# A change to a kernel

A Trainium2 kernel in raw Bass. Each change is traced through the code before it is run; then its result is given, and at the end why.

## The inputs

From the reference program:

~~~python
kernel_name = 'mk_seq_preln_d1_jaxref_r8_9dc5e4'
~~~

The reference program's inputs, by name, type and shape:

~~~text
L0_attn_x: float32 [4, 1024, 128]
L0_attn_Wq: float32 [1024, 128]
L0_attn_Wk: float32 [1024, 128]
L0_attn_Wv: float32 [1024, 128]
L0_attn_Wo: float32 [128, 1024]
L0_attn_bo: float32 [128]
L0_ffn_w_gate: float32 [352, 128]
L0_ffn_w_up: float32 [352, 128]
L0_ffn_w_down: float32 [128, 352]
~~~

## The kernel

This version passes the check below. Parts that the changes do not touch are left out, as marked.

~~~python
import math
from contextlib import ExitStack
import concourse.bass as bass
from concourse import mybir
F32 = mybir.dt.float32
F32R = mybir.dt.float32r
BF16 = mybir.dt.bfloat16
F16 = mybir.dt.float16
U32 = mybir.dt.uint32
ALU = mybir.AluOpType
ACT = mybir.ActivationFunctionType
AX = mybir.AxisListType
P = 128
B, N, DIM = 4, 1024, 128
HEADS, DH = 16, 64
FF = 352
PAIRS = HEADS // 2
NPAIR = B * PAIRS
TILES = B * N // P
TB = N // P
HALF = N // 2
JT = N // P
IT = HALF // P
SLOTS = JT
QB = 16
FFC = [(0, 128), (128, 128), (256, 96)]
SCALE = float(DH) ** -0.5
LN_EPS = 1e-5
SM_EPS = 1e-10
LIFT = 64.0
EPS_LIFTED = SM_EPS * math.exp(SCALE * LIFT)
VC = 2 * DH + 1
OT = 256
LOW_POOL = 6
MAGIC_HALF = 1.5 * 2.0 ** 22
EXPONENT = 0x7F800000
JOBS = [("q0", 0, (0, 1), (0, 2), (0, 2)), ("m", 1, (0, 1), (0, 2), None), ("q1", 1, (0, 3), (0, 4), (0, 4)),
        ("k0", 0, (0, 5), (0, 6), (0, 6)), ("t0", 0, (0, 7), (1, 0), None), ("m", 0, (1, 1), (1, 2), None),
        ("k1", 1, (1, 1), (1, 2), (1, 2)), ("o0", 0, (1, 3), None, (1, 4)), ("t1", 1, (1, 5), (1, 6), None),
        ("h", 0, (1, 7), (2, 0), None), ("w2", 0, (1, 7), (2, 0), None), ("o1", 1, (1, 7), None, (2, 0)),
        ("m", 1, (2, 1), (2, 2), None), ("d", 1, (2, 3), None, (2, 4)), ("w0", 1, (2, 3), (2, 4), None),
        ("v0", 0, (2, 3), (2, 4), (2, 4)), ("x", 0, (2, 7), (3, 0), None), ("n0", 0, (2, 7), (3, 0), (3, 0)),
        ("w1", 0, (2, 7), (3, 0), None), ("v1", 1, (2, 7), (3, 0), (3, 0)), ("g", 0, (3, 1), (3, 2), (3, 2)),
        ("u", 1, (3, 1), None, (3, 2)), ("m", 1, (3, 3), (3, 4), None), ("n1", 0, (3, 3), (3, 4), (3, 4))]
ON_PE, ON_ACT, ON_DVE = 2, 3, 4
AT_H = ((3, 4), (0, 0), (1, 0), (1, 2))
AT_ROOT, AT_STATS, AT_X = (2, 0), (2, 0), ((2, 2), (2, 4), (2, 6), (2, 6))
AT_LN_STATS, AT_LN_MEAN, AT_LN = ((1, 0), (1, 4)), (1, 6), ((2, 2), (2, 4))
AT_W = ((1, 0), (1, 4), (1, 6), (1, 6))
W_QUANT = ((3, AT_W), (3, AT_X), (4, AT_W))
FIRST_FFN = PAIRS + 1
EARLY = (B - 1) * TB
def wait(eng, sem, n):
    if isinstance(n, int) and n <= 0:
        return
    eng.wait_ge(sem, n)
def flags(r):
    first = FIRST_FFN
    return 2 <= r <= NPAIR + 1, 1 <= r <= NPAIR, r < NPAIR, first <= r < first + EARLY, first < r <= first + EARLY
def runs(r, n):
    prev, cur, nxt, ffn_x, ffn_h = flags(r)
    name = JOBS[n][0][0]
    if name in "qkv":
        return nxt
    if name in "to":
        return prev
    if name in "xgu":
        return ffn_x
    if name in "hd":
        return ffn_h
    if name == "n":
        return r < B - 1
    if name == "w":
        return r == W_QUANT[int(JOBS[n][0][1])][0]
    return cur if JOBS[n][ON_PE][0] < 3 else nxt
def job_before(r, n):
    for back in range(2):
        if r - back < 0:
            return None
        for m in reversed(range(n if back == 0 else len(JOBS))):
            if JOBS[m][1] == JOBS[n][1] and runs(r - back, m):
                return m, back
    return None
def job_ready(g, r, n):
    def of(r, last=len(JOBS)):
        return sum(1 for m in range(last) if JOBS[m][1] == JOBS[n][1] and runs(r, m))
    return sum(of(a) for a in range(r)) + of(r) * (g - r) + of(r, n + 1)
def jobs_at(engine, r, k, s):
    return [n for n, job in enumerate(JOBS) if job[engine] == (k, s) and runs(r, n)]
def build(nc, x, wq, wk, wv, wo, bo, w_gate, w_up, w_down, out):
    with ExitStack() as ctx:
        def sb(name, shape, dt=F32):
            return ctx.enter_context(nc.sbuf_tensor(name, shape, dt))
        def psum(name, shape):
            return ctx.enter_context(nc.psum_tensor(name, shape, F32))
        def sem(name):
            return ctx.enter_context(nc.semaphore(name))
        ident = sb("ident", [P, P])
        x2 = sb("x2", [P, B, TB, DIM])
        xT = [sb(f"xT_{part}", [P, B, N], F16) for part in ("high", "low")]
        xn = sb("xn", [P, TB, DIM])
        bo_b = sb("bo_b", [P, DIM])
        eps = sb("ln_eps", [P, TB])
        half = sb("minus_half", [P, TB])
        var_eps = sb("var_eps", [P, TB])
        stats = sb("stats", [P, TB, 6])
        mv = sb("mv", [P, TB, 2])
        rstd = sb("rstd", [P, TB])
        q_hl = [sb(f"q_hl{n}", [P, N], F32R) for n in range(4)]
        q_hm = [sb(f"q_hm{n}", [DH + 2, N], F32R) for n in range(4)]
        k_hh = [sb(f"k_hh{n}", [P, N], F32R) for n in range(4)]
        k_l1 = [sb(f"k_l1{n}", [DH + 2, N], F32R) for n in range(4)]
        w_scale = sb("w_scale", [P, 3, PAIRS])
        pair_scale = sb("pair_scale", [P, 2])
        w_inv = sb("w_inv", [P, 3, PAIRS])
        wT = [sb(f"wT_{part}", [P, 3, PAIRS, P], F16) for part in ("high", "low")]
        wo_s = sb("wo_s", [P, PAIRS, DIM])
        v = [sb(f"v{n}", [P, JT, 2, VC + 1], F16) for n in range(2)]
        probs = [sb(f"probs{n}", [P, JT, HALF]) for n in range(2)]
        p_low = [sb(f"p_low{n}", [P, JT, HALF], F16) for n in range(2)]
        w_raw = probs[0][:, 0:6, :].rearrange("p a (b d) -> p (a b) d", d=DIM).rearrange("p (m a) d -> p m a d", m=3)
        negm = [sb(f"negm{n}", [P, IT]) for n in range(2)]
        mhl = sb("mhl", [P, 2, IT])
        m_row = [sb(f"m_row{n}", [2 * IT, P]) for n in range(2)]
        den = sb("den", [P, 2, 2])
        rden = sb("rden", [P, 2, 2])
        oscl = [sb(f"oscl{n}", [P, 2, 2 * DH]) for n in range(2)]
        o_n = [sb(f"o_n{n}", [P, TB, 2 * DH]) for n in range(2)]
        oT = sb("oT", [P, N])
        st = [psum(f"st{n}", [P, HALF]) for n in range(2)]
        sm = psum("sm", [P, 2, 512])
        ob = [psum(f"ob{n}", [P, 512]) for n in range(2)]
        mb = [psum(f"mb{n}", [P, 512]) for n in range(2)]
        s_x = [sem(f"x_loaded{b}") for b in range(B)]
        s_c = sem("consts_loaded")
        s_id = sem("ident_made")
        s_hf = sem("ln_consts_made")
        s_wl = [sem(f"{w}_loaded") for w in ("wq", "wk", "wv", "wo")]
        s_vs = sem("w_scale_step")
        s_ws = [sem(f"{w}_scaled") for w in ("wq", "wk", "wv", "wo")]
        s_ps = sem("pair_scale_made")
        s_wt = sem("w_turned")
        s_wh = sem("wT_high_made")
        s_we = sem("wT_low_made")
        s_init = sem("ones_made")
        s_dl = sem("ln_step")
        s_rs = sem("rstd_step")
        s_xn = sem("xn_made")
        s_xt = sem("xn_turned")
        s_xh = sem("xT_high_made")
        s_xe = sem("xT_low_made")
        s_hi = sem("hi_made")
        s_lo = sem("lo_made")
        s_dq = sem("q_hi_doubled")
        s_dk = sem("k_hi_doubled")
        s_vh = sem("v_high_made")
        s_ob = sem("o_taken")
        s_v = sem("v_made")
        s_lp = sem("p_low_by_pool")
        s_ld = sem("p_low_by_dve")
        s_st = sem("scores_t_ready")
        s_ex = sem("exp_done")
        s_sm = sem("scores_ready")
        s_mx = sem("max_taken")
        s_nm = sem("negmax_step")
        s_mr = sem("max_row_made")
        s_md = [sem(f"max_rows_placed{n}") for n in range(2)]
        s_pv = sem("pv_done")
        s_on = sem("o_normalised")
        s_nr = sem("norm_step")
        s_ot = sem("oT_made")
        s_x2 = sem("x2_added")
        s_bo = sem("bias_added")
        mb_ready = [sem(f"mb_ready{n}") for n in range(2)]
        s_out = sem("out_written")
        ffn = Ffn(nc, sb, sem, st, [sm[:, n, :] for n in range(2)], ob, mb, probs, xn,
                  (stats, mv, var_eps, rstd), (eps, half))
        def output_of(g, q, k, bank):
            back = 1 if bank == 0 else 2
            pq, pk = (q, k - back) if k >= back else (1 - q, k + 4 - back)
            return 2 * (4 * (g - 1) + k - back) + bank, pq, pk // 2, (pk % 2) * IT + 2 * bank
        def taken(m, g):
            name, unit = JOBS[m][0], JOBS[m][ON_PE][0]
            c = int(name[1:] or 0)
            if name[0] in "qk":
                return s_lo, 8 * g + (0 if name[0] == "q" else 4) + 2 * c + 2
            if name[0] == "v":
                return s_v, 2 * g + c + 1
            if name[0] == "t":
                return s_ot, 2 * (g - 2) + c + 1
            if name[0] == "o":
                return s_x2, 2 * (g - 2) + c + 1
            if name[0] == "n":
                return s_xe, 2 * (g + 1) + c + 1
            if name[0] == "w":
                return ffn.s_we, c + 1
            if name in ffn.taken:
                return ffn.taken[name], g - FIRST_FFN + (name in "xgu")
            return s_mr, 4 * (g - 1) + unit + 2
        def scale_of(name, h):
            m = "qk".index(name[0])
            return pair_scale[h * DH:(h + 1) * DH, m:m + 1]
        def low_part(eng, b, j, n):
            p = probs[b][:, j:j + n, :].rearrange("p j i -> p (j i)")
            return eng.tensor_tensor(p_low[b][:, j:j + n, :].rearrange("p j i -> p (j i)"), p,
                                     p.bitcast(BF16)[:, 1::2], ALU.subtract)
        def scale_w(eng, m):
            eng.tensor_tensor(w_raw[:, m, :, :], w_raw[:, m, :, :],
                              w_inv[:, m, :].unsqueeze(2).to_broadcast([P, PAIRS, DIM]), ALU.mult).then_inc(s_ws[m], 1)
        x_t = x.rearrange("b (t p) d -> p b t d", p=P)
        out_t = out.rearrange("b (t p) d -> p (b t) d", p=P)
        block = ctx.enter_context(nc.Block())
        def rounds(eng, body):
            def alone(r):
                body(r, r, (r + 1) % 2)
            for r in range(5):
                alone(r)
            with eng.Fori(2, FIRST_FFN // 2) as i:
                body(2 * i + 1, 5, 0)
                body(2 * i + 2, 6, 1)
            for r in range(FIRST_FFN, FIRST_FFN + 2):
                alone(r)
            with eng.Fori(FIRST_FFN // 2 + 1, NPAIR // 2 - 1) as i:
                body(2 * i + 1, FIRST_FFN + 2, 0)
                body(2 * i + 2, FIRST_FFN + 3, 1)
            for r in range(NPAIR - 1, NPAIR + 2):
                alone(r)
        @block.sync
        def _(sp):
            sp.dma_start(x2[:, 0, :, :], x_t[:, 0, :, :]).then_inc(s_x[0], 16)
            for m, w in enumerate((wq, wk, wv)):
                sp.dma_start(w_raw[:, m, :, :], w.rearrange("(a p) d -> p a d", p=P)).then_inc(s_wl[m], 16)
            sp.dma_start(bo_b[:, :], bo.partition_broadcast(P)).then_inc(s_c, 16)
            sp.dma_start(wo_s[:, :, :], wo.rearrange("a p d -> p a d")).then_inc(s_wl[3], 16)
# ... lines 235 to 237 left out
            def round_(g, r, q):
                prev, cur, nxt, ffn_x, ffn_h = flags(r)
                def place_max(k):
                    head, half = (k + 1) // 2 % 2, (k + 1) % 2
                    n, u = 2 * (q if k < 3 else 1 - q) + head, (k + 1) % 2
                    wait(sp, s_mr, 4 * (g - 1) + k + 2)
                    for part in range(2):
                        sp.dma_start(q_hm[n][DH + part:DH + part + 1, half * HALF:(half + 1) * HALF].bitcast(F32)
                                     .rearrange("a (t i) -> a t i", t=IT), m_row[u][part * IT:(part + 1) * IT, :]
                                     ).then_inc(s_md[u], 16)
                if cur:
                    place_max(0)
                if nxt:
                    n = 2 * (1 - q)
                    wait(sp, s_hi, 8 * g + 4)
                    for h in range(2):
                        sp.dma_start(q_hm[n + h][0:DH, :].bitcast(F32), q_hl[n + h][0:DH, :].bitcast(F32)).then_inc(s_dq, 16)
                if cur:
                    place_max(1)
                if nxt:
                    wait(sp, s_hi, 8 * g + 8)
                    for h in range(2):
                        sp.dma_start(k_hh[n + h][DH:P, :].bitcast(F32), k_hh[n + h][0:DH, :].bitcast(F32)).then_inc(s_dk, 16)
                if cur:
                    place_max(2)
                if ffn_h:
# ... lines 264 to 269 left out
        def _(pool):
# ... lines 271 to 278 left out
            def root(b):
                pool.wait_ge(s_dl, 3 * b + 3)
                pool.tensor_tensor(var_eps[:, :], mv[:, :, 1], eps[:, :], ALU.add).then_inc(s_rs, 1)
                pool.wait_ge(s_rs, 2 * b + 1)
                pool.tensor_tensor(rstd[:, :], var_eps[:, :], half[:, :], ALU.pow).then_inc(s_rs, 1)
            def bias(b):
                pool.wait_ge(s_xn, 2 * (b + 1))
                pool.tensor_tensor(x2[:, b, :, :], x2[:, b, :, :],
                                   bo_b[:, :].unsqueeze(1).to_broadcast([P, TB, DIM]), ALU.add).then_inc(s_bo, 1)
# ... lines 288 to 295 left out
            def round_(g, r, q):
                prev, cur, nxt, ffn_x, ffn_h = flags(r)
                for k in range(4):
                    for s in range(SLOTS):
                        if cur and s % 2 and s < LOW_POOL:
                            wait(pool, s_ex, 32 * (g - 1) + 8 * k + s + 1)
                            low_part(pool, k % 2, s - 1, 2).then_inc(s_lp, 1)
                        if s == 2 and (prev if k < 2 else cur):
                            join(g, q, k, 1)
                        if s == 6 and (prev if k < 1 else cur):
                            join(g, q, k, 0)
                        if ffn_x and (k, s) == AT_ROOT:
# ... lines 308 to 312 left out
            def join(g, q, k, bank):
                at, pq, head, t = output_of(g, q, k, bank)
                o = oscl[bank][:, :, :]
                wait(pool, s_ob, at + 1)
                pool.tensor_tensor(o_n[pq][:, t:t + 2, head * DH:(head + 1) * DH], o[:, :, 0:DH],
                                   o[:, :, DH:2 * DH], ALU.add).then_inc(s_on, 1)
# ... lines 319 to 321 left out
        def _(pe):
            pe.wait_ge(s_id, 2)
            def turn_x(bank, b, c):
                pe.wait_ge(s_xn, 2 * b + c + 1)
                for t in range(4):
                    last = pe.transpose(bank[:, t * P:(t + 1) * P], xn[:, 4 * c + t, :], ident[:, :])
                return last
# ... lines 329 to 341 left out
            def of_pair(w, m, g):
                return w[:, m, bass.ds(g % PAIRS, 1), :].rearrange("p a n -> p (a n)")
            def of_batch(x, g, at, n):
                return x[:, bass.ds(g // PAIRS, 1), at:at + n].rearrange("p a n -> p (a n)")
# ... lines 346 to 381 left out
            def round_(g, r, q):
                prev, cur, nxt, ffn_x, ffn_h = flags(r)
                for k in range(4):
                    head, half = k // 2, k % 2
                    unit = 4 * (g - 1) + k
                    def scores(s):
                        n = 2 * q + 1 if k < 2 else 2 * (1 - q)
                        if k == 2 and s == 0:
                            wait(pe, s_lo, 8 * (g + 1))
                            wait(pe, s_dk, 32 * (g + 1))
                        if s % 2 == 0:
                            wait(pe, s_mx, 4 * (unit + 2) + s // 2)
                        t = half * IT + s // 2
                        pe.matmul(sm[:, s % 2, :], q_hl[n][:, t * P:(t + 1) * P],
                                  k_hh[n][:, (s % 2) * 512:(s % 2 + 1) * 512], start=True, stop=True
                                  ).then_inc(s_sm, 1)
                    for s in range(SLOTS):
                        slot = 8 * k + s
                        has_max = cur if k < 2 else nxt
                        if has_max and s % 2:
                            scores(s)
                        if cur:
                            n = 2 * q + head
                            if slot == 0:
# ... lines 406 to 411 left out
                            pe.matmul(st[s % 2][:, :], k_l1[n][:, s * P:(s + 1) * P],
                                      q_hm[n][:, half * HALF:(half + 1) * HALF], start=False, stop=True
                                      ).then_inc(s_st, 1)
                        if prev if k == 0 else cur:
                            pq, ph = (1 - q, 1) if k == 0 else (q, (k - 1) // 2)
                            bank, low, t = s // 4, s // 2 % 2, 2 * (s // 4) + s % 2
                            if s % 4 == 0:
                                wait(pe, s_ob, 2 * (unit - 1) + bank - 1)
                            if k == 1 and s == 0:
                                wait(pe, s_v, 2 * g)
                            for j in range(JT):
                                if s == 0 and j == 0:
                                    wait(pe, s_ex, 8 * unit - 1)
                                if s == 0 and j == JT - 1:
                                    wait(pe, s_ex, 8 * unit)
                                if s == 2 and j == 0:
                                    wait(pe, s_lp, LOW_POOL // 2 * unit)
                                if s == 2 and j == LOW_POOL:
                                    wait(pe, s_ld, (JT - LOW_POOL) * unit)
                                if low:
                                    p = p_low[1 - k % 2][:, j, t * P:(t + 1) * P]
# ... lines 433 to 435 left out
                                last = pe.matmul(ob[bank][:, o:o + VC], p, v[pq][:, j, ph, 0:VC],
                                                 start=(j == 0 and s % 4 == 0), stop=(j == JT - 1 and low == 1),
                                                 skip_group_check=True)
                            if s % 4 == 3:
# ... lines 440 to 442 left out
                        for n in jobs_at(ON_PE, r, k, s):
                            job(JOBS[n][0], g, r, q, n)
                if r == B - 2:
                    pe.wait_ge(s_xe, 2 * B)
                if r == W_QUANT[2][0]:
                    pe.wait_ge(ffn.s_we, 3)
            rounds(pe, round_)
            ffn.tensor(pe, ident)
        @block.scalar
        def _(act):
            def high_x(b, c, bank):
                nc.scalar.activation(xT[0][:, b, c * HALF:(c + 1) * HALF], bank[:, :], ACT.Copy).then_inc(s_xh, 1)
            for c in range(2):
                act.wait_ge(s_xt, c + 1)
                high_x(0, c, mb[c])
            act.wait_ge(s_vs, 6)
            for a in range(PAIRS):
                last = nc.scalar.activation(w_raw[:, 1, a, :], w_raw[:, 1, a, :], ACT.Copy, scale=w_inv[:, 1, a:a + 1])
            last.then_inc(s_ws[1], 1)
            for n in range(6):
                act.wait_ge(s_wt, n + 1)
                nc.scalar.activation(wT[0][:, n // 2, n % 2 * 4:n % 2 * 4 + 4, :].rearrange("p a n -> p (a n)"),
                                     (st + ob + mb)[n][:, :], ACT.Copy).then_inc(s_wh, 1)
            def take(name, g, r, q, m):
                bank, c = mb[JOBS[m][1]], int(name[1:] or 0)
                cols = slice(c * HALF, (c + 1) * HALF)
                ready = job_ready(g, r, m)
                if name[0] in "qk":
                    if name == "q0":
                        wait(act, s_ps, g + 1)
                    wait(act, mb_ready[JOBS[m][1]], ready)
                    for h in range(2):
                        dst = (q_hl if name[0] == "q" else k_hh)[2 * (1 - q) + h]
                        nc.scalar.activation(dst[0:DH, cols], bank[h * DH:(h + 1) * DH, :], ACT.Copy,
                                             scale=scale_of(name, h)).then_inc(s_hi, 1)
                elif name[0] == "t":
                    wait(act, mb_ready[JOBS[m][1]], ready)
                    nc.scalar.activation(oT[:, cols], bank[:, :], ACT.Copy).then_inc(s_ot, 1)
                elif name[0] == "v":
                    wait(act, mb_ready[JOBS[m][1]], ready)
                    nc.scalar.activation(v[1 - q][:, 4 * c:4 * c + 4, :, 0:DH],
                                         bank[:, :].rearrange("p (t h d) -> p t h d", t=4, h=2), ACT.Copy).then_inc(s_vh, 1)
                elif name[0] == "n":
                    wait(act, mb_ready[JOBS[m][1]], ready)
                    high_x(r + 1, c, bank)
                elif name[0] == "w":
                    wait(act, mb_ready[JOBS[m][1]], ready)
                    ffn.take_weights(bank, c)
                elif name in "xgh":
                    wait(act, mb_ready[JOBS[m][1]], ready)
                    ffn.take_scalar(name, bank)
                elif name[0] == "m":
                    wait(act, mb_ready[JOBS[m][1]], ready)
                    nc.scalar.activation(m_row[(JOBS[m][ON_PE][0] + 1) % 2][:, :], bank[0:2 * IT, 0:P], ACT.Copy
                                         ).then_inc(s_mr, 1)
            def round_(g, r, q):
                prev, cur, nxt, ffn_x, ffn_h = flags(r)
                for k in range(4):
                    unit = 4 * (g - 1) + k
                    for s in range(SLOTS):
                        for n in jobs_at(ON_ACT, r, k, s):
                            take(JOBS[n][0], g, r, q, n)
                        if cur:
                            wait(act, s_st, 32 * (g - 1) + 8 * k + s + 1)
                            if s == 0:
                                wait(act, s_pv, 2 * (unit - 1))
                            nc.scalar.activation(probs[k % 2][:, s, :], st[s % 2][:, :], ACT.Exp, scale=SCALE
                                                 ).then_inc(s_ex, 1)
                        if s == 2 and (prev if k < 2 else cur):
                            scaled(g, q, k, 1)
                        if s == 6 and (prev if k < 1 else cur):
                            scaled(g, q, k, 0)
            def scaled(g, q, k, bank):
                at = output_of(g, q, k, bank)[0]
                wait(act, s_nr, 2 * at + 2)
                wait(act, s_on, at - 1)
                for t in range(2):
                    last = nc.scalar.activation(oscl[bank][:, t, :], ob[bank][:, t * OT:t * OT + 2 * DH], ACT.Copy,
                                                scale=rden[:, bank, t:t + 1])
                last.then_inc(s_ob, 1)
            rounds(act, round_)
            ffn.scalar(act)
        @block.vector
        def _(dve):
            def ln_stats(b, c):
                if c == 0:
                    dve.wait_ge(s_x[b], 16)
                    wait(dve, s_dl, 3 * b)
                for t in range(4 * c, 4 * c + 4):
                    last = nc.vector.bn_stats(stats[:, t, :], x2[:, b, t, :])
                last.then_inc(s_dl, 1)
            def ln_mean(b):
                dve.wait_ge(s_dl, 3 * b + 2)
                wait(dve, s_xn, 2 * b)
                for t in range(TB):
                    last = nc.vector.bn_aggr(mv[:, t, :], stats[:, t, :])
                last.then_inc(s_dl, 1)
            def ln(b, c):
                if c == 0:
                    dve.wait_ge(s_rs, 2 * b + 2)
                    wait(dve, s_xe, 2 * b)
                for t in range(4 * c, 4 * c + 4):
                    last = nc.vector.tensor_scalar(xn[:, t, :], x2[:, b, t, :], mv[:, t, 0:1], rstd[:, t:t + 1],
                                                   ALU.subtract, ALU.mult)
                last.then_inc(s_xn, 1)
            def low_x(b, c, bank):
                high = xT[0][:, b, c * HALF:(c + 1) * HALF]
                dve.wait_ge(s_xh, 2 * b + c + 1)
                nc.vector.tensor_tensor(xT[1][:, b, c * HALF:(c + 1) * HALF], bank[:, :], high, ALU.subtract
                                        ).then_inc(s_xe, 1)
            ln_stats(0, 0)
            ln_stats(0, 1)
            ln_mean(0)
            for m in range(3):
                dve.wait_ge(s_wl[m], 16)
                nc.vector.tensor_reduce(w_inv[:, m, :], w_raw[:, m, :, :], AX.X, ALU.max, apply_absolute_value=True
                                        ).then_inc(s_vs, 1)
            dve.wait_ge(s_vs, 3)
            nc.vector.tensor_scalar(w_inv[:, :, :], w_inv[:, :, :], 2.0 ** -100, None, ALU.max).then_inc(s_vs, 1)
            dve.wait_ge(s_vs, 4)
            nc.vector.tensor_scalar(w_scale[:, :, :].bitcast(U32), w_inv[:, :, :].bitcast(U32), EXPONENT, None,
                                    ALU.bitwise_and).then_inc(s_vs, 1)
            dve.wait_ge(s_vs, 5)
            nc.vector.reciprocal(w_inv[:, :, :], w_scale[:, :, :]).then_inc(s_vs, 1)
            dve.wait_ge(s_vs, 6)
            scale_w(nc.vector, 0)
            ln(0, 0)
            ln(0, 1)
            for n in range(6):
                if n == 2:
                    for c in range(2):
                        low_x(0, c, mb[c])
                dve.wait_ge(s_wh, n + 1)
                cols = slice(n % 2 * 4, n % 2 * 4 + 4)
                nc.vector.tensor_tensor(wT[1][:, n // 2, cols, :].rearrange("p a n -> p (a n)"), (st + ob + mb)[n][:, :],
                                        wT[0][:, n // 2, cols, :].rearrange("p a n -> p (a n)"), ALU.subtract
                                        ).then_inc(s_we, 1)
            for n in range(4):
                nc.vector.memset(k_l1[n][DH:DH + 2, :].bitcast(F32), 1.0).then_inc(s_init, 1)
            for n in range(2):
                nc.vector.memset(v[n][:, :, :, 2 * DH:VC], 1.0).then_inc(s_init, 1)
            def take(name, g, r, q, m):
                bank, c = mb[JOBS[m][1]], int(name[1:] or 0)
                cols = slice(c * HALF, (c + 1) * HALF)
                if name[0] in "qk":
                    for h in range(2):
                        n = 2 * (1 - q) + h
                        hi = (q_hl if name[0] == "q" else k_hh)[n][0:DH, cols]
                        lo = q_hl[n][DH:P, cols] if name[0] == "q" else k_l1[n][0:DH, cols]
                        wait(dve, s_hi, 8 * g + (0 if name[0] == "q" else 4) + 2 * c + h + 1)
                        nc.vector.scalar_tensor_tensor(out=lo, in0=bank[h * DH:(h + 1) * DH, :], scalar=scale_of(name, h),
                                                       in1=hi.bitcast(F32), op0=ALU.mult, op1=ALU.subtract).then_inc(s_lo, 1)
                elif name[0] == "v":
                    part = v[1 - q][:, 4 * c:4 * c + 4, :, :]
                    wait(dve, s_vh, 2 * g + c + 1)
                    nc.vector.tensor_tensor(part[:, :, :, DH:2 * DH], bank[:, :].rearrange("p (t h d) -> p t h d", t=4, h=2),
                                            part[:, :, :, 0:DH], ALU.subtract).then_inc(s_v, 1)
                elif name[0] == "n":
                    low_x(r + 1, c, bank)
                elif name in "gud":
                    wait(dve, mb_ready[JOBS[m][1]], job_ready(g, r, m))
                    ffn.take_vector(dve, name, bank, x2, g)
                elif name[0] == "o":
                    dst = x2[:, bass.ds((g - 2) // PAIRS, 1), 4 * c:4 * c + 4, :].rearrange("p a t d -> p (a t d)")
                    wait(dve, mb_ready[JOBS[m][1]], job_ready(g, r, m))
                    if r <= 2 or r == FIRST_FFN:
                        dve.wait_ge(s_bo, 1 if r <= 2 else B)
                    wait(dve, s_x2, 2 * (g - 2) + c)
                    nc.vector.tensor_tensor(dst, dst, bank[:, :], ALU.add).then_inc(s_x2, 1)
            def sums(g, q, k, bank):
                at = output_of(g, q, k, bank)[0]
                wait(dve, s_pv, at + 1)
                nc.vector.tensor_scalar(den[:, bank, :], ob[bank][:, 2 * DH:2 * DH + OT + 1:OT], EPS_LIFTED, None, ALU.add
                                        ).then_inc(s_nr, 1)
                wait(dve, s_nr, 2 * at + 1)
                nc.vector.reciprocal(rden[:, bank, :], den[:, bank, :]).then_inc(s_nr, 1)
            def low(unit, b, j):
                wait(dve, s_ex, 8 * unit + j + 1)
                low_part(dve, b, j, 1).then_inc(s_ld, 1)
            def round_(g, r, q):
                prev, cur, nxt, ffn_x, ffn_h = flags(r)
                if nxt:
                    wait(dve, s_lo, 8 * g)
                    scale = w_scale[:, 0:2, bass.ds(g % PAIRS, 1)].rearrange("p m a -> p (m a)")
                    nc.vector.tensor_tensor(pair_scale[:, :], scale, scale, ALU.max).then_inc(s_ps, 1)
                for k in range(4):
                    unit = 4 * (g - 1) + k
                    for s in range(SLOTS):
                        has_max = cur if k < 2 else nxt
                        if has_max and s % 2:
                            wait(dve, s_sm, 8 * (unit + 2) + s + 1)
                            nc.vector.tensor_reduce(negm[k % 2][:, s // 2:s // 2 + 1], sm[:, :, :].rearrange("p a n -> p (a n)"),
                                                    AX.X, ALU.max, negate=True).then_inc(s_mx, 1)
                        if has_max and s == SLOTS - 1:
                            wait(dve, s_mx, 4 * (unit + 3))
                            nc.vector.tensor_scalar(mhl[:, 0, :].bitcast(F32R), negm[k % 2][:, :], LIFT, None, ALU.add
                                                    ).then_inc(s_nm, 1)
                            wait(dve, s_nm, 2 * (unit + 2) + 1)
                            nc.vector.scalar_tensor_tensor(out=mhl[:, 1, :], in0=negm[k % 2][:, :], scalar=LIFT, in1=mhl[:, 0, :],
                                                           op0=ALU.add, op1=ALU.subtract).then_inc(s_nm, 1)
                        if s == 0 and (prev if k == 0 else cur):
                            low(unit - 1, 1 - k % 2, JT - 1)
                        if cur and LOW_POOL < s:
                            low(unit, k % 2, s - 1)
                        if s == 1 and (prev if k < 2 else cur):
                            sums(g, q, k, 1)
                        if s == 5 and (prev if k < 1 else cur):
                            sums(g, q, k, 0)
                        for n in jobs_at(ON_DVE, r, k, s):
                            take(JOBS[n][0], g, r, q, n)
                        if r < B - 1:
                            if (k, s) in AT_LN_STATS:
                                ln_stats(r + 1, AT_LN_STATS.index((k, s)))
                            if (k, s) == AT_LN_MEAN:
                                ln_mean(r + 1)
                            if (k, s) in AT_LN:
                                ln(r + 1, AT_LN.index((k, s)))
                        for n, (at, places) in enumerate(W_QUANT):
                            for part, place in enumerate(places):
                                if r == at and (k, s) == place:
                                    ffn.quant_weights(dve, n, part)
                        ffn.beside_vector(dve, x2, g, (k, s), ffn_x, ffn_h)
            rounds(dve, round_)
            ffn.vector(dve, x2, s_pv, s_x2)
class Ffn:
    STEPS = 10
    LATE = (TILES - EARLY) // 2
    def __init__(self, nc, sb, sem, st, sm, ob, mb, probs, xn, ln_small, ln_consts):
        self.nc = nc
        self.gate, self.up, self.turn, self.down = st, sm, ob, mb
        self.wgu = sb("wgu", [P, 6, DIM])
        self.wd = sb("wd", [P, FF])
        self.wguT = sb("wguT", [P, 2, FF])
        self.wdT = sb("wdT", [P, 3, DIM])
        self.eps, self.half = ln_consts
        self.spare = sb("spare", [P, 1])
        w = 3 * DIM
        small = sb("q_small", [P, 3, 24])
        self.small = (small[:, 0, :], small[:, 1, :], small[:, 2, :],
                      sb("qv", [P, w])[:, :], sb("qw", [P, w])[:, :])
        self.st1 = sb("stats1", [P, 6])
        self.mv1 = sb("mv1", [P, 2])
        self.ve1 = sb("var_eps1", [P, 1])
        self.rs1 = sb("rstd1", [P, 1])
        flat, at = xn[:, :, :].rearrange("p t d -> p (t d)"), 2 * FF
        self.th, self.hq = flat[:, 0:FF], flat[:, FF:at]
        self.xq, self.xqT1 = flat[:, at:at + DIM], flat[:, at + DIM:at + 2 * DIM]
        flat = self.wgu[:, :, :].rearrange("p c d -> p (c d)")
        self.ha, self.hT1 = flat[:, 0:FF], flat[:, FF:FF + 3 * P].rearrange("p (c n) -> p c n", c=3)
        nb = N // QB
        big = self.wd[:, 0:3 * nb].rearrange("p (a n) -> p a n", a=3)
        flat = probs[0][:, :, :].rearrange("p a b -> p (a b)")
        self.big = (big[:, 0, :], big[:, 1, :], big[:, 2, :],
                    flat[:, 0:N], flat[:, N:2 * N])
        self.xqT = flat[:, 2 * N:3 * N]
        flat = probs[1][:, :, :].rearrange("p a b -> p (a b)")
        self.sg = flat[:, 0:2 * FF].rearrange("p (t n) -> p t n", t=2)
        self.h = flat[:, N:N + 2 * FF].rearrange("p (t n) -> p t n", t=2)
        self.hT = flat[:, 2 * N:2 * N + 2 * 3 * P].rearrange("p (t c n) -> p t c n", t=2, c=3)
        self.ga = flat[:, 3 * N:3 * N + 2 * FF].rearrange("p (t n) -> p t n", t=2)
        self.xn = xn
        self.xc = [self.xqT[:, n * 2 * P:(n + 1) * 2 * P] for n in range(self.LATE)]
        self.st8, self.mv8, self.ve8, self.rs8 = ln_small
        self.s_wz = sem("w_zeroed")
        self.s_wl = sem("ffn_w_loaded")
        self.s_q = sem("quant_step")
        self.s_we = sem("wT_made")
        self.s_st = sem("ln2_stats_step")
        self.s_rt = sem("ln2_root_step")
        self.s_xn = sem("ln2_done")
        self.s_xqT = sem("xqT1_made")
        self.s_th = sem("tanh_made")
        self.s_ha = sem("gate_taken")
        self.s_hm = sem("hidden_made")
        self.s_hT = sem("hT1_made")
        self.s_fin = sem("tile_final")
        self.taken = {"x": self.s_xqT, "g": self.s_ha, "u": self.s_hm, "h": self.s_hT, "d": self.s_fin}
        self.s_xt = sem("late_x_turned")
        self.s_xe = sem("late_xT_made")
        self.s_gu = sem("late_gate_up_ready")
        self.s_si = sem("late_tanh_made")
        self.s_lg = sem("late_gate_taken")
        self.s_h = sem("late_hidden_made")
        self.s_ht = sem("late_h_turned")
        self.s_he = sem("late_hT_made")
        self.s_dn = sem("late_down_ready")
        self.s_lf = sem("late_tile_final")
    def load(self, sp, w_gate, w_up, w_down):
        sp.wait_ge(self.s_wz, 1)
        for n, w in enumerate((w_gate, w_up)):
            sp.dma_start(self.wgu[:, 3 * n:3 * n + 2, :], w[0:2 * P, :].rearrange("(c p) d -> p c d", p=P)
                         ).then_inc(self.s_wl, 16)
            sp.dma_start(self.wgu[0:FF - 2 * P, 3 * n + 2, :], w[2 * P:FF, :]).then_inc(self.s_wl, 16)
        sp.dma_start(self.wd[:, :], w_down).then_inc(self.s_wl, 16)
    def constants(self, pool):
        pool.memset(self.wgu[:, :, :], 0.0).then_inc(self.s_wz, 1)
    def quant(self, dve, scratch, data, width, at, part=None):
        nc, q = self.nc, self.s_q
        nb = width // QB
        amax, scale, inv = (a[:, 0:nb] for a in scratch[0:3])
        v, w = (a[:, 0:width] for a in scratch[3:5])
        def blocks(a):
            return a.rearrange("p (n k) -> p n k", k=QB)
        def spread(a):
            return a.unsqueeze(2).to_broadcast([P, nb, QB])
        if part in (None, 0):
            nc.vector.tensor_reduce(amax, blocks(data), AX.X, ALU.max, apply_absolute_value=True).then_inc(q, 1)
            dve.wait_ge(q, at + 1)
            nc.vector.tensor_scalar(scale, amax, 1.0 / 6.0, 1e-12, ALU.mult, ALU.max).then_inc(q, 1)
            dve.wait_ge(q, at + 2)
            nc.vector.tensor_scalar(inv, scale, 1.0 + 2.0 ** -23, None, ALU.mult).then_inc(q, 1)
            dve.wait_ge(q, at + 3)
            nc.vector.reciprocal(inv, inv).then_inc(q, 1)
            dve.wait_ge(q, at + 4)
            nc.vector.tensor_tensor(blocks(v), blocks(data), spread(inv), ALU.mult).then_inc(q, 1)
        if part in (None, 1):
            dve.wait_ge(q, at + 5)
            nc.vector.tensor_scalar(w.bitcast(U32), v.bitcast(U32), EXPONENT, None, ALU.bitwise_and).then_inc(q, 1)
            dve.wait_ge(q, at + 6)
            nc.vector.tensor_scalar(w, w, 1.0, MAGIC_HALF, ALU.max, ALU.mult).then_inc(q, 1)
        if part in (None, 2):
            dve.wait_ge(q, at + 7)
            nc.vector.tensor_tensor(v, v, w, ALU.add).then_inc(q, 1)
            dve.wait_ge(q, at + 8)
            nc.vector.tensor_tensor(v, v, w, ALU.subtract).then_inc(q, 1)
        if part in (None, 3):
            dve.wait_ge(q, at + 9)
            nc.vector.tensor_tensor(blocks(data), blocks(v), spread(scale), ALU.mult).then_inc(q, 1)
    def quant_weights(self, dve, n, part):
        if n == 0 and part == 0:
            dve.wait_ge(self.s_wl, 16 * 5)
        if part == 0:
            wait(dve, self.s_q, self.STEPS * n)
        w = self.wd[:, :] if n == 2 else self.wgu[:, 3 * n:3 * n + 3, :].rearrange("p c d -> p (c d)")
        self.quant(dve, self.small, w, FF if n == 2 else 3 * DIM, self.STEPS * n, part)
    def turn_weights(self, pe, bank, n, ident):
        pe.wait_ge(self.s_q, self.STEPS * (n + 1))
        for c, (at, m) in enumerate(FFC):
            if n == 2:
                last = pe.transpose(bank[0:m, c * P:(c + 1) * P], self.wd[:, at:at + m], ident[:, :])
            else:
                last = pe.transpose(bank[:, at:at + m], self.wgu[0:m, 3 * n + c, :], ident[0:m, 0:m])
        return last
    def take_weights(self, bank, n):
        nc = self.nc
        if n == 2:
            for c, (at, m) in enumerate(FFC):
                last = nc.scalar.activation(self.wdT[0:m, c, :], bank[0:m, c * P:(c + 1) * P], ACT.Copy)
        else:
            last = nc.scalar.activation(self.wguT[:, n, :], bank[:, 0:FF], ACT.Copy)
        last.then_inc(self.s_we, 1)
    def tile(self, x2, n):
        return x2[:, :, :, :].rearrange("p b t d -> p (b t) d")[:, bass.ds(n, 1), :].rearrange("p a d -> p (a d)")
    def steps(self, n, hidden):
        return self.STEPS * (3 + hidden) + 2 * self.STEPS * n
    def beside_vector(self, dve, x2, g, here, ffn_x, ffn_h):
        nc = self.nc
        n = g - FIRST_FFN
        for part, place in enumerate(AT_H):
            if here == place and part == 0 and ffn_x:
                dve.wait_ge(self.s_hm, n + 1)
                self.quant(dve, self.small, self.hq[:, :], FF, self.steps(n, True), part)
            elif here == place and part and ffn_h:
                self.quant(dve, self.small, self.hq[:, :], FF, self.steps(n - 1, True), part)
        if ffn_x:
            x = self.tile(x2, n)
            if here == AT_STATS:
                nc.vector.bn_stats(self.st1[:, :], x).then_inc(self.s_st, 1)
                dve.wait_ge(self.s_st, 2 * n + 1)
                nc.vector.memset(self.spare[:, :], 0.0)
                nc.vector.bn_aggr(self.mv1[:, :], self.st1[:, :]).then_inc(self.s_st, 1)
            if here == AT_X[0]:
                dve.wait_ge(self.s_rt, 2 * n + 2)
                nc.vector.tensor_scalar(self.xq[:, :], x, self.mv1[:, 0:1], self.rs1[:, :], ALU.subtract, ALU.mult
                                        ).then_inc(self.s_xn, 1)
                dve.wait_ge(self.s_xn, n + 1)
            for part, place in enumerate(AT_X):
                if here == place:
                    self.quant(dve, self.small, self.xq[:, :], DIM, self.steps(n, False), part)
    def root(self, pool, g):
        n = g - FIRST_FFN
        pool.wait_ge(self.s_st, 2 * n + 2)
        pool.tensor_tensor(self.ve1[:, :], self.mv1[:, 1:2], self.eps[:, 0:1], ALU.add).then_inc(self.s_rt, 1)
        pool.wait_ge(self.s_rt, 2 * n + 1)
        pool.tensor_tensor(self.rs1[:, :], self.ve1[:, :], self.half[:, 0:1], ALU.pow).then_inc(self.s_rt, 1)
    def job(self, pe, name, bank, g, ident):
        n = g - FIRST_FFN
        if name == "x":
            pe.wait_ge(self.s_q, self.steps(n, False) + self.STEPS)
            return pe.transpose(bank[:, 0:P], self.xq[:, :], ident[:, :])
        if name in "gu":
            if name == "g":
                pe.wait_ge(self.s_xqT, n + 1)
            return pe.matmul(bank[:, 0:FF], self.xqT1[:, :], self.wguT[:, int(name == "u"), :], start=True, stop=True)
        if name == "h":
            pe.wait_ge(self.s_q, self.steps(n - 1, True) + self.STEPS)
            for c, (at, m) in enumerate(FFC):
                last = pe.transpose(bank[0:m, c * P:(c + 1) * P], self.hq[:, at:at + m], ident[:, :])
            return last
        pe.wait_ge(self.s_hT, n)
        for c, (at, m) in enumerate(FFC):
            last = pe.matmul(bank[:, 0:DIM], self.hT1[0:m, c, :], self.wdT[0:m, c, :], start=(c == 0), stop=(c == 2))
        return last
    def take_scalar(self, name, bank):
        nc = self.nc
        if name == "x":
            nc.scalar.activation(self.xqT1[:, :], bank[:, 0:P], ACT.Copy).then_inc(self.s_xqT, 1)
        elif name == "g":
            nc.scalar.activation(self.th[:, :], bank[:, 0:FF], ACT.Tanh, scale=0.5).then_inc(self.s_th, 1)
        else:
            m = FFC[2][1]
            nc.scalar.activation(self.hT1[:, 0:2, :].rearrange("p c n -> p (c n)"), bank[:, 0:2 * P], ACT.Copy)
            nc.scalar.activation(self.hT1[0:m, 2, :], bank[0:m, 2 * P:3 * P], ACT.Copy).then_inc(self.s_hT, 1)
    def take_vector(self, dve, name, bank, x2, g):
# ... lines 857 to 866 left out
        else:
            x = self.tile(x2, n - 1)
            nc.vector.tensor_tensor(x, x, bank[:, 0:DIM], ALU.add).then_inc(self.s_fin, 1)
    def store(self, sp, out_t, s_out, x2, g):
        n = g - FIRST_FFN
        sp.wait_ge(self.s_fin, n)
        sp.dma_start(out_t[:, bass.ds(n - 1, 1), :].rearrange("p a d -> p (a d)"), self.tile(x2, n - 1)
                     ).then_inc(s_out, 16)
    def sync(self, sp, out_t, s_out, x2):
        for i in range(self.LATE):
            sp.wait_ge(self.s_lf, 2 * i + 2)
            sp.dma_start(out_t[:, EARLY + 2 * i:EARLY + 2 * i + 2, :], x2[:, B - 1, 2 * i:2 * i + 2, :]).then_inc(s_out, 16)
        sp.wait_ge(s_out, 16 * (EARLY + self.LATE))
    def gpsimd(self, pool):
        steps = 2 * EARLY
        pool.wait_ge(self.s_st, steps + 2)
        pool.tensor_tensor(self.ve8[:, :], self.mv8[:, :, 1], self.eps[:, :], ALU.add).then_inc(self.s_rt, 1)
        pool.wait_ge(self.s_rt, steps + 1)
        pool.tensor_tensor(self.rs8[:, :], self.ve8[:, :], self.half[:, :], ALU.pow).then_inc(self.s_rt, 1)
    def late_steps(self, i):
        return self.STEPS * (3 + 2 * EARLY + 2 + i)
# ... lines 888 to 893 left out
        def gate_up(i):
            pe.wait_ge(self.s_xe, i // 2 + 1)
            for t in range(2):
                wait(pe, self.s_h, 2 * (i - 1) + t + 1)
                x_t = self.xc[i][:, t * P:(t + 1) * P]
                pe.matmul(self.gate[t][:, 0:FF], x_t, self.wguT[:, 0, :], start=True, stop=True)
                pe.matmul(self.up[t][:, 0:FF], x_t, self.wguT[:, 1, :], start=True, stop=True).then_inc(self.s_gu, 1)
# ... lines 901 to 923 left out
        def tanh(i):
            for t in range(2):
                act.wait_ge(self.s_gu, 2 * i + t + 1)
                wait(act, self.s_lg, 2 * i)
                nc.scalar.activation(self.sg[:, t, :], self.gate[t][:, 0:FF], ACT.Tanh, scale=0.5).then_inc(self.s_si, 1)
# ... lines 929 to 956 left out
        def add(i):
            for t in range(2):
                dve.wait_ge(self.s_dn, 2 * i + t + 1)
                dst = x[:, 2 * i + t, :]
                nc.vector.tensor_tensor(dst, dst, self.down[t][:, 0:DIM], ALU.add).then_inc(self.s_lf, 1)
# ... lines 962 to 976 left out
def kernel(L0_attn_x, L0_attn_Wq, L0_attn_Wk, L0_attn_Wv, L0_attn_Wo, L0_attn_bo, L0_ffn_w_gate, L0_ffn_w_up,
# ... lines 978 to 993 left out
    aps = [nc.dram_tensor(n, a.shape, mybir.dt.from_np(a.dtype), kind="ExternalInput").ap() for n, a in arrays.items()]
    out = nc.dram_tensor("out", (B, N, DIM), F32, kind="ExternalOutput").ap()
# ... lines 996 to 998 left out
~~~

## The check

Each version is built for the chip and then run in the instruction-level simulator with its race detector on. The run must end, and the outputs must be finite and agree with the reference within bounds. A version can fail by a data race, a semaphore race, a deadlock, NaN or inf, wrong values, a read of memory that it has not written, or a refusal by the build. The simulator fills memory that was never written with NaN and refuses most reads of bytes that still belong to an earlier tile. The race detector takes semaphore waits and drains, with what follows from them, as order. Queue order serves between TensorE's matmuls and transposes, except in the row-tile case below; on another engine it does not order a compute instruction's write after an earlier compute instruction's read, whatever the distance. It also counts as data races, when nothing orders them, two engines on one PSUM bank and 32-partition quadrant, reads included; two matmuls from different row tiles of one tiling mode into one bank and quadrant; and two Pool instructions in which different Q7 cores both read or both write the same 16 partitions, the cores being counted from each operand's start partition. A wait on an engine's compute instruction covers its earlier compute instructions. Most reads of SBUF or PSUM bytes last written under another tensor's name are refused, padding included.

## Change 1, to the kernel above

~~~diff
--- before.py
+++ after.py
@@ -31,7 +31,7 @@
 EPS_LIFTED = SM_EPS * math.exp(SCALE * LIFT)
 VC = 2 * DH + 1
 OT = 256
-LOW_POOL = 6
+LOW_POOL = 8
 MAGIC_HALF = 1.5 * 2.0 ** 22
 EXPONENT = 0x7F800000
 JOBS = [("q0", 0, (0, 1), (0, 2), (0, 2)), ("m", 1, (0, 1), (0, 2), None), ("q1", 1, (0, 3), (0, 4), (0, 4)),
@@ -640,7 +640,7 @@
                             wait(dve, s_nm, 2 * (unit + 2) + 1)
                             nc.vector.scalar_tensor_tensor(out=mhl[:, 1, :], in0=negm[k % 2][:, :], scalar=LIFT, in1=mhl[:, 0, :],
                                                            op0=ALU.add, op1=ALU.subtract).then_inc(s_nm, 1)
-                        if s == 0 and (prev if k == 0 else cur):
+                        if LOW_POOL < JT and s == 0 and (prev if k == 0 else cur):
                             low(unit - 1, 1 - k % 2, JT - 1)
                         if cur and LOW_POOL < s:
                             low(unit, k % 2, s - 1)
~~~

### Trace

1. Hunk 1 sets `LOW_POOL` from 6 to 8. It touches Pool's `low_part` calls on `probs`/`p_low`, `s_lp`, PE's waits on `s_lp` and `s_ld`, and DVE's `low`. Hunk 2 guards DVE's slot-0 `low` with `LOW_POOL < JT`, which is 8 < 8, so false.

2. Pool coverage. `if cur and s % 2 and s < LOW_POOL` now holds for s = 1, 3, 5, 7. `low_part(pool, k % 2, s - 1, 2)` covers j = 0-1, 2-3, 4-5, 6-7. The last slice is `6:8` of 8, in bounds. The wait at s = 7 is `32*(g-1)+8*k+8`, exactly the exp of j = 7. The operand types are those already used for j = 0..5, there is no PSUM operand, and every access starts at partition 0, so each core keeps its own partitions.

3. DVE. `LOW_POOL < s` is 8 < s, never true for s ≤ 7, and slot 0 is guarded off. Does anything still await `s_ld`? PE's wait needs `j == LOW_POOL`, while j stops at 7. No printed wait remains. Had slot 0 stayed, j = 7 would be written twice; the guard closes that.

4. PE counts. The wait is `LOW_POOL // 2 * unit` = 4·unit, with four increments per unit. First: g=1, k=1, unit 1 asks 4, which unit 0 supplies. Middle: g=9, k=2, unit 34 asks 136 = 34·4. Last: g=33, k=0, unit 128 asks 512; 32 rounds · 4 · 4 = 512. The first low matmul is at s = 2, and the wait stands before its j = 0, so it covers all eight j.

5. WAR on `p_low` and `probs`. Pool writing unit u follows `s_ex`, whose ACT stream passed `wait(act, s_pv, 2 * (unit - 1))`, hence PE finished unit u-2. ACT overwriting `probs` needs Pool's reads of u-2 finished: PE passed `s_lp` before the PV outputs that raise `s_pv`. This now includes j = 6, 7. Both are ordered.

6. Does the new s = 7 piece close a cycle? PE at unit u, s = 2 now needs Pool past `join(…, 0)` at unit u-1, s = 6. That join needs ACT `scaled` at (u-1, 6), which needs DVE `sums` at (u-1, 5) and PE's bank 0 of (u-1, 3). ACT's `s_on` wait there is at-1 with at = 2(u-2), meaning joins through unit u-2, s = 6, earlier on Pool. Everything lies before PE's (u, 2). Pool's `AT_ROOT` (2,0) waits on DVE's stats at (2,0), which needs nothing from this later low piece. The placement of Pool's other LN work is left out; its printed waits (`s_dl`, `s_xn`) name DVE steps through (2,4).

7. Removed DVE waits on `s_ex`: did a DVE write lean on them? `negm` reuse is covered by the next unit's `s_nm` wait. `mhl` reuse is covered against its own reads by `s_mx`, and against PE's transpose by the `s_sm` wait at s = 7. `den` alternates banks, with `s_nr` 2·at+1 covering the earlier reciprocal. `rden` follows `s_pv` at+1, which PE raised after `s_ob` at-1, so ACT's read of output at-2 is over. `k_l1` and `v` writes follow `s_hi` or `s_vh`, thus ACT and PE.

8. Removed PE wait on `s_ld`: did PE, or ACT behind it, lean on it for DVE progress? `s_mx` gives that through round 32, k = 1. Beyond that, `ob` reuse goes by `s_ob`, behind `s_nr`; `mb` reuse goes by the `taken` semaphores. ACT's `th` rewrite in round 32 at (3,2) follows DVE's read in round 31, which the `s_mx` waits of round 32 cover.

9. `x2` read by `bn_stats` at g = 9, (2,0): `o0` wrote tile 0 at (1,4), and `o1`'s `wait(dve, s_x2, …)` in the same slot precedes the stats. The `quant` steps carry cumulative `s_q` waits. Neither used `s_ex`.

10. Late FFN reuse of `probs`: Pool now reads j = 6, 7 of the last unit. PE waits 512 on `s_lp` before the last PV ends. ACT's `sg` write waits on `s_gu` from PE after that. DVE's late entry receives `s_pv`, but its lines are left out; a wait on the final count would cover Pool too.

11. Weighing: the counts match and no printed wait is orphaned. The riskiest new access is Pool's read and write of j = 6, 7 at s = 7. It is closed by `wait(pool, s_ex, …+s+1)` ahead and `wait(pe, s_lp, LOW_POOL // 2 * unit)` behind. The residual risk is a hidden use of `s_ld` or hidden late waits. The forecast is a pass, probably with more load on Pool.

Verdict before the run: it passes the check (chance of passing: 90 in 100).

### Result

The version passed the check.

## Why change 1 passed

A near version failed with a data race:

~~~text
RaceCondition: Single-core race (core 0)
WRITE(p_low0) without proper synchronization with prior op WRITE(p_low0) which is Pool instruction #22, but this WRITE is only synchronized with Pool instructions through #17.
Prior Instruction I-455 :  PL TensorTensor wait:S[exp_done]>=8 out=[dt.float16@p_low0_set+3072:[[4096, 128], [1, 1024]]] in=[dt.float32@probs0_set+3072:[[4096, 128], [1, 1024]], dt.bfloat16@probs0_set+6145:[[8192, 128], [2, 1024]]] op=AluOpType.subtract  update:S[p_low_by_pool]++1
[cut]
~~~

From that version to this one:

~~~diff
--- before.py
+++ after.py
@@ -641,5 +641,5 @@
                             nc.vector.scalar_tensor_tensor(out=mhl[:, 1, :], in0=negm[k % 2][:, :], scalar=LIFT, in1=mhl[:, 0, :],
                                                            op0=ALU.add, op1=ALU.subtract).then_inc(s_nm, 1)
-                        if s == 0 and (prev if k == 0 else cur):
+                        if LOW_POOL < JT and s == 0 and (prev if k == 0 else cur):
                             low(unit - 1, 1 - k % 2, JT - 1)
                         if cur and LOW_POOL < s:
~~~

With `LOW_POOL` at 8, Pool's calls at s = 1, 3, 5, 7 write all eight slices of `p_low`. The easiest break was DVE's slot-0 call `low(unit - 1, 1 - k % 2, JT - 1)`, which writes slice 7. The other DVE call is already dead, since `LOW_POOL < s` never holds for s up to 7. The guard `LOW_POOL < JT` removes the slot-0 call.

The near version lacks that guard. Its message names Pool's write of `p_low0` at offset 3072, 1024 elements long, after `S[exp_done]>=8`: slices 6 and 7 of unit 0. The second write is cut from the message; it is likely DVE's `low(0, 0, 7)`, elements 3584 to 4095. DVE waits only on `s_ex` there, and exp completion says nothing about Pool's subtraction. The message gives the deciding rule: a write must be synchronised with the earlier write, and this one reached Pool only through #17, not #22.

In the original kernel the same DVE line was safe because Pool stopped at slice 5.

With a single writer, PE's `wait(pe, s_lp, LOW_POOL // 2 * unit)` asks 4 per unit, which Pool's four increments supply. `j == LOW_POOL` never holds for j up to 7, so no printed wait on `s_ld` remains.

On a chip. No chip run of this version is shown, and a pass in the simulator leaves that open.

The trace in hindsight. The forecast was right. Step 3 decided it: it saw that without the guard slice 7 would be written twice, the collision the near version's message fits. Step 4 recounts correctly: 4 at unit 1, 136 at unit 34, 512 at unit 128. Step 10 rested on left-out late-entry lines ("a wait on the final count would cover Pool too"), and step 6 left part of Pool's LN placement open. For the checker, the pass settles those doubts and the removed-wait questions of steps 7 (`s_ex`) and 8 (`s_ld`): no race or deadlock was reported. Step 11's "probably with more load on Pool" is a timing guess, not run.

To carry over. When a split constant hands one engine all of a buffer's slices, check each call of the other engine with a hard-coded index such as `JT - 1`, and check that the consumer's waits match the new increment counts.
